# A change to a kernel

A Trainium2 kernel in Tile for eight cores. Each change is traced through the code before it is run; then its result is given, and at the end why.

## The inputs

From the reference program:

~~~python
kernel_name = 'mk_seq_preln_d1_jaxref_r4_31269d'
~~~

The reference program's inputs, by name, type and shape, before any split over the cores:

~~~text
L0_attn_hidden_states: bfloat16 [1, 2048, 1024]
L0_attn_wq: bfloat16 [1024, 1024]
L0_attn_bq: bfloat16 [1024]
L0_attn_wk: bfloat16 [1024, 1024]
L0_attn_bk: bfloat16 [1024]
L0_attn_wv: bfloat16 [1024, 1024]
L0_attn_bv: bfloat16 [1024]
L0_attn_wl: bfloat16 [1024, 1024]
L0_attn_bl: bfloat16 [1024]
L0_ffn_w1: bfloat16 [2752, 1024]
L0_ffn_w2: bfloat16 [2752, 1024]
L0_ffn_w3: bfloat16 [1024, 2752]
~~~

## The kernel

This version passes the check below. Lines that stand in the diff are not repeated here, as marked.

~~~python
from contextlib import ExitStack
from concourse import bass, mybir
# ... lines 3 to 8 stand in the diff
AX = mybir.AxisListType
AXES = ("core_a", "core_b", "hbm")
GROUPS = [list(range(8))]
NF4 = [-1.0, -0.6961928009986877, -0.5250730514526367, -0.39491748809814453, -0.28444138169288635,
       -0.18477343022823334, -0.09105003625154495, 0.0, 0.07958029955625534, 0.16093020141124725,
# ... lines 14 to 22 stand in the diff
        "L0_attn_wq": (None, AXES),
        "L0_attn_wk": (None, AXES),
# ... lines 25 to 31 stand in the diff
    x_in = ins["L0_attn_hidden_states"][0]
    wqkv = [ins["L0_attn_wq"], ins["L0_attn_wk"], ins["L0_attn_wv"]]
# ... lines 34 to 39 stand in the diff
        const = es.enter_context(tc.sbuf_pool(name="const", bufs=1))
        qp = es.enter_context(tc.sbuf_pool(name="quant", bufs=1))
        psA = es.enter_context(tc.psum_pool(name="psA", bufs=1))
# ... lines 43 to 206 stand in the diff
                for j in range(4):
# ... lines 208 to 258 stand in the diff
                gu = psM.tile([128, 2, 256], F32, name="gu", tag="pm")
                for s in range(2):
                    for k in range(8):
                        nc.tensor.matmul(gu[0:m, s, :], w12T[c][:, k, o + s * m:o + s * m + m], x2T[:, k, :],
# ... lines 263 to 322 stand in the diff
~~~

## The check

Each version is built for the chip and then run in the instruction-level simulator with its race detector on. The run must end, and the outputs must be finite and agree with the reference within bounds. A version can fail by a data race, a semaphore race, a deadlock, NaN or inf, wrong values, a read of memory that it has not written, or a refusal by the build. The simulator fills memory that was never written with NaN and refuses most reads of bytes that still belong to an earlier tile. Tile gives a tile its slot at its first write; tiles of one tag take their slots in the order in which the code first writes them, while other ready work may be reordered; a deadlock over slots is found when the kernel is built.

## Change 1, to the kernel above

~~~diff
--- before.py
+++ after.py
@@ -3,6 +3,7 @@
 from concourse.masks import make_identity
 F32 = mybir.dt.float32
 BF16 = mybir.dt.bfloat16
+FP16 = mybir.dt.float16
 I16 = mybir.dt.int16
 ALU = mybir.AluOpType
 ACT = mybir.ActivationFunctionType
@@ -14,9 +15,15 @@
        0.24611230194568634, 0.33791524171829224, 0.44070982933044434, 0.5626170039176941,
        0.7229568362236023, 1.0]
 QS = 32767.0
-CS = 16384.0
-W12_CHUNKS = [(0, 6), (6, 11), (11, 16), (16, 22)]
-W3_CHUNKS = [(0, 12), (12, 22)]
+U = 1.125 / 4096.0
+ACT_STEPS = [14, 0, 13, 1, 12, 2]
+DVE_STEPS = [7, 6, 8, 5, 9, 4, 10, 3, 11]
+W12 = [(0, 3), (3, 7), (7, 10), (10, 14), (14, 18), (18, 22)]
+W3 = [(0, 0, 6), (0, 6, 11), (1, 0, 6), (1, 6, 11)]
+NMAX = 1024
+def fp16(v):
+    import struct
+    return struct.unpack("e", struct.pack("e", v))[0]
 def input_shard_spec():
     return {
         "L0_attn_hidden_states": (None, AXES, None),
@@ -25,7 +32,6 @@
         "L0_attn_wv": (None, AXES),
         "L0_ffn_w1": (None, AXES),
         "L0_ffn_w2": (None, AXES),
-        "L0_ffn_w3": (AXES, None),
     }
 def kernel(tc, ins, outs):
     nc = tc.nc
@@ -34,6 +40,7 @@
     bqkv = [ins["L0_attn_bq"], ins["L0_attn_bk"], ins["L0_attn_bv"]]
     w1, w2, w3 = ins["L0_ffn_w1"], ins["L0_ffn_w2"], ins["L0_ffn_w3"]
     out = outs[0]
+    pid = nc.sync.partition_id()
     es = ExitStack()
     with es:
         big = es.enter_context(tc.sbuf_pool(name="big", bufs=1, reuse_waits="tile"))
@@ -43,164 +50,269 @@
         psM = es.enter_context(tc.psum_pool(name="psM", bufs=2))
         psT = es.enter_context(tc.psum_pool(name="psT", bufs=2))
         XB = 49152
+        ncol = [(t1 - t0) * 256 - (128 if t1 == 22 else 0) for t0, t1 in W12]
         wqkvT = big.tile([128, 8, 3072], BF16, name="wqkvT", offset=0)
-        n0 = [(t1 - t0) * 256 - (128 if t1 == 22 else 0) for t0, t1 in W12_CHUNKS]
-        w12T = [None] * 4
-        w12T[0] = big.tile([128, 8, n0[0]], BF16, name="w12T0", offset=XB)
-        w12T[1] = big.tile([128, 8, n0[1]], BF16, name="w12T1", offset=XB + 16 * n0[0])
+        w12T = [None] * len(W12)
+        off = XB
+        for c in range(3):
+            w12T[c] = big.tile([128, 8, ncol[c]], BF16, name=f"w12T{c}", offset=off)
+            off += 16 * ncol[c]
+        keep = es.enter_context(tc.sbuf_pool(name="keep", bufs=1))
+        apool_es = ExitStack()
+        ap = apool_es.enter_context(tc.sbuf_pool(name="attn", bufs=1))
+        x = ap.tile([128, 2, 1024], BF16, name="x")
+        wraw = ap.tile([128, 3, 1024], BF16, name="wraw", tag="U")
+        nc.sync.dma_start(out=x[:, 0, :], in_=x_in[0:128, :])
+        for i in range(3):
+            nc.sync.dma_start(out=wraw[:, i, :].rearrange("p (t c) -> p t c", c=128),
+                              in_=wqkv[i].rearrange("(t p) c -> p t c", p=128))
+            if i == 0:
+                nc.sync.dma_start(out=x[:, 1, :], in_=x_in[128:256, :])
+        raws = {}
+        def load(c, eng):
+            if c < len(W12):
+                t0, t1 = W12[c]
+                raw = qp.tile([128, NMAX], BF16, name=f"raw{c}", tag="raw", bufs=2)
+                full = min(t1, 21)
+                dst = raw[:, 0:(full - t0) * 256].rearrange("p (t s c) -> p t s c", s=2, c=128)
+                for s, w in enumerate((w1, w2)):
+                    eng.dma_start(out=dst[:, :, s, :], in_=w[t0 * 128:full * 128, :].rearrange("(t p) c -> p t c", p=128))
+                    if t1 == 22:
+                        eng.dma_start(out=raw[64 * s:64 * s + 64, (21 - t0) * 256:(21 - t0) * 256 + 128],
+                                      in_=w[2688:2752, :])
+            else:
+                b, j0, j1 = W3[c - len(W12)]
+                raw = qp.tile([128, NMAX], BF16, name=f"raw{c}", tag="raw", bufs=2)
+                if j1 == 11:
+                    nc.vector.memset(raw[64:128, (11 - j0) * 128 - 64:(11 - j0) * 128], 0.0)
+                rows = w3[bass.ds(pid * 64 + b * 512, 64), :]
+                for a in range(2):
+                    e = min(a * 1408 + j1 * 128, 2752)
+                    s = a * 1408 + j0 * 128
+                    nc.sync.dma_start(out=raw[64 * a:64 * a + 64, 0:e - s], in_=rows[:, s:e])
+            raws[c] = raw
+        load(0, nc.sync)
+        load(1, nc.sync)
+        biasp = ap.tile([128, 3072], BF16, name="biasp")
+        nc.gpsimd.memset(biasp[:], 0.0)
         ident = const.tile([128, 128], BF16, name="ident")
         make_identity(nc, ident[:])
         ones = const.tile([128, 128], BF16, name="ones")
         nc.gpsimd.memset(ones[:], 1.0)
-        keep = es.enter_context(tc.sbuf_pool(name="keep", bufs=1))
-        apool_es = ExitStack()
-        ap = apool_es.enter_context(tc.sbuf_pool(name="attn", bufs=1))
-        x = ap.tile([128, 2, 1024], BF16, name="x", tag="x")
-        for T in range(2):
-            nc.sync.dma_start(out=x[:, T, :], in_=x_in[T * 128:(T + 1) * 128, :])
-        wraw = []
-        for i in range(3):
-            t = ap.tile([128, 8, 128], BF16, name=f"wraw{i}", tag="wraw", bufs=2)
-            nc.sync.dma_start(out=t[:], in_=wqkv[i].rearrange("(t p) c -> p t c", p=128))
-            wraw.append(t)
-        biasp = ap.tile([128, 3072], BF16, name="biasp")
-        nc.gpsimd.memset(biasp[:], 0.0)
         for i in range(3):
             nc.sync.dma_start(out=biasp[0:1, i * 1024:(i + 1) * 1024], in_=bqkv[i][:].unsqueeze(0))
-        def load_w12(c):
-            t0, t1 = W12_CHUNKS[c]
-            raw = qp.tile([128, 1536], BF16, name=f"raw{c}", tag="raw", bufs=2)
-            v = raw[:, 0:n0[c]].rearrange("p (t s c) -> p t s c", s=2, c=128) if t1 < 22 else None
-            full = t1 if t1 < 22 else 21
-            for s, w in enumerate((w1, w2)):
-                if t1 < 22:
-                    dst = v[:, :, s, :]
-                else:
-                    dst = raw[:, 0:(21 - t0) * 256].rearrange("p (t s c) -> p t s c", s=2, c=128)[:, :, s, :]
-                nc.sync.dma_start(out=dst, in_=w[t0 * 128:full * 128, :].rearrange("(t p) c -> p t c", p=128))
-                if t1 == 22:
-                    nc.sync.dma_start(out=raw[64 * s:64 * s + 64, (21 - t0) * 256:(21 - t0) * 256 + 128],
-                                      in_=w[2688:2752, :])
-            return raw
-        def load_w3(c):
-            t0, t1 = W3_CHUNKS[c]
-            e = min(t1 * 128, 2752)
-            raw = qp.tile([128, 1536], BF16, name=f"raw3{c}", tag="raw", bufs=2)
-            nc.sync.dma_start(out=raw[:, 0:e - t0 * 128], in_=w3[:, t0 * 128:e])
-            return raw
+        nbias = const.tile([128, len(ACT_STEPS)], F32, name="nbias")
+        step_w = const.tile([128, len(ACT_STEPS) + 1, 128], FP16, name="step_w")
+        offset = 0.0
+        half = []
+        for j, k in enumerate(ACT_STEPS):
+            h = fp16((NF4[k + 1] - NF4[k]) * 0.5)
+            half.append(h)
+            offset += h if k >= 7 else -h
+            nc.gpsimd.memset(nbias[:, j:j + 1], -(NF4[k] + NF4[k + 1]) * 0.5 * QS)
+        def step_consts():
+            for j, h in enumerate(half + [U]):
+                nc.vector.tensor_scalar(step_w[:, j, :], ident[:], h, None, op0=ALU.mult)
         def transpose_cols(src, n, dst):
             g = 0
             while g < n:
                 w = min(1024, n - g)
                 pt = psT.tile([128, 1024], BF16, name="pt", tag="pt")
                 for b in range(0, w, 128):
-                    k = min(128, w - b)
-                    nc.tensor.transpose(pt[0:k, b:b + 128], src[:, g + b:g + b + k], ident[:])
-                if w % 128 == 0:
-                    nc.scalar.copy(dst[:, g:g + w], pt[:, 0:w])
-                else:
-                    f = w - w % 128
-                    if f:
-                        nc.scalar.copy(dst[:, g:g + f], pt[:, 0:f])
-                    nc.scalar.copy(dst[0:w - f, g + f:g + f + 128], pt[0:w - f, f:f + 128])
+                    nc.tensor.transpose(pt[:, b:b + 128], src[:, g + b:g + b + 128], ident[:])
+                nc.scalar.copy(dst[:, g:g + w], pt[:, 0:w])
                 g += w
-        def quantize(raw, n, res):
-            nb = n // 64
-            am = qp.tile([128, 24], F32, name="am", tag="am", bufs=2)
-            z = qp.tile([128, 24], F32, name="z", tag="z", bufs=2)
-            r = qp.tile([128, 24], F32, name="r", tag="r", bufs=2)
-            rv = raw[:, 0:n].rearrange("p (b e) -> p b e", e=64)
-            nc.vector.tensor_reduce(am[:, 0:nb], rv, axis=AX.X, op=ALU.max, apply_absolute_value=True)
-            nc.vector.tensor_scalar(z[:, 0:nb], am[:, 0:nb], 0.0, None, op0=ALU.is_equal)
-            nc.vector.tensor_tensor(z[:, 0:nb], z[:, 0:nb], am[:, 0:nb], op=ALU.add)
-            nc.vector.reciprocal(r[:, 0:nb], z[:, 0:nb])
-            q = qp.tile([128, 1536], I16, name="q", tag="q", bufs=1)
-            nc.vector.scalar_tensor_tensor(
-                q[:, 0:n].rearrange("p (b e) -> p b e", e=64), rv, QS,
-                r[:, 0:nb].unsqueeze(2).to_broadcast([128, nb, 64]), op0=ALU.mult, op1=ALU.mult)
-            acc = qp.tile([128, 1536], I16, name="acc", tag="acc", bufs=2)
-            for k in range(15):
-                b = (NF4[k] + NF4[k + 1]) * 0.5 * QS
-                d = float(round(NF4[k + 1] * CS) - round(NF4[k] * CS))
-                m = acc if k == 0 else qp.tile([128, 1536], I16, name="m", tag="m", bufs=3)
-                if k >= 7:
-                    nc.vector.tensor_scalar(m[:, 0:n], q[:, 0:n], b, d, op0=ALU.is_gt, op1=ALU.mult)
-                else:
-                    nc.vector.tensor_scalar(m[:, 0:n], q[:, 0:n], b, -d, op0=ALU.is_le, op1=ALU.mult)
-                if k:
-                    nc.vector.tensor_tensor(acc[:, 0:n], acc[:, 0:n], m[:, 0:n], op=ALU.add)
-            nc.vector.scalar_tensor_tensor(
-                res[:, 0:n].rearrange("p (b e) -> p b e", e=64),
-                acc[:, 0:n].rearrange("p (b e) -> p b e", e=64), 1.0 / CS,
-                am[:, 0:nb].unsqueeze(2).to_broadcast([128, nb, 64]), op0=ALU.mult, op1=ALU.mult)
-        wst = ap.tile([128, 3072], BF16, name="wst")
-        for i in range(3):
-            transpose_cols(wraw[i][:].rearrange("p t c -> p (t c)"), 1024, wst[:, i * 1024:(i + 1) * 1024])
-        c1 = tc.collective(replica_groups=GROUPS, sems=5, shared_outs=[wqkvT[:], w12T[0][:], w12T[1][:]])
-        cc = es_c1 = ExitStack()
-        cc = es_c1.enter_context(c1)
-        for i in range(3):
-            inc = cc.remote_dma_broadcast_einops(
-                wqkvT[:, :, i * 1024:(i + 1) * 1024], wst[:, i * 1024:(i + 1) * 1024], remote_sem=cc.sems[i],
-                repeat="R p f -> S p R f")
-            cc.wait_inc(cc.sems[i], inc, acquire=[wqkvT[:, :, i * 1024:(i + 1) * 1024]])
-        def layernorm(src, dst):
+        def ln_T(src, T):
             st = ap.tile([128, 2, 6], F32, name="st", tag="st", bufs=2)
             for h in range(2):
                 nc.vector.bn_stats(st[:, h, :], src[:, h * 512:(h + 1) * 512])
             mv = ap.tile([128, 2], F32, name="mv", tag="mv", bufs=2)
             nc.vector.bn_aggr(mv[:], st[:])
             rs = ap.tile([128, 1], F32, name="rs", tag="rs", bufs=2)
-            nc.scalar.activation(rs[:], mv[:, 1:2], ACT.Sqrt, bias=eps[:], scale=1.0)
-            nc.vector.reciprocal(rs[:], rs[:])
-            nc.vector.tensor_scalar(dst, src, mv[:, 0:1], rs[:], op0=ALU.subtract, op1=ALU.mult)
-        eps = const.tile([128, 1], F32, name="eps")
-        nc.vector.memset(eps[:], 1e-5)
-        xT = ap.tile([128, 8, 256], BF16, name="xT", tag="xT")
-        xTv = ap.tile([128, 8, 256], BF16, name="xTv", tag="xTv")
-        def ln_T(src, T):
+            nc.gpsimd.tensor_scalar(rs[:], mv[:, 1:2], 1e-5, -0.5, op0=ALU.add, op1=ALU.pow)
             xn = ap.tile([128, 1024], BF16, name="xn", tag="xn", bufs=2)
-            layernorm(src, xn[:])
+            nc.vector.tensor_scalar(xn[:], src, mv[:, 0:1], rs[:], op0=ALU.subtract, op1=ALU.mult)
             pt = psT.tile([128, 1024], BF16, name="pt", tag="pt")
             for k in range(8):
                 nc.tensor.transpose(pt[:, k * 128:(k + 1) * 128], xn[:, k * 128:(k + 1) * 128], ident[:])
             return pt
+        xT = ap.tile([128, 8, 256], BF16, name="xT")
+        xTv = ap.tile([128, 8, 256], BF16, name="xTv")
+        wst = ap.tile([128, 3072], BF16, name="wst", tag="wst")
+        col1 = ExitStack()
+        cc = col1.enter_context(tc.collective(replica_groups=GROUPS, sems=6,
+                                              shared_outs=[wqkvT[:]] + [w12T[c][:] for c in range(3)]))
+        def send(cc, sem, dst, src):
+            inc = cc.remote_dma_broadcast_einops(dst, src, remote_sem=sem, repeat="R p f -> S p R f")
+            cc.wait_inc(sem, inc, acquire=[dst])
+        def share_qkv(i):
+            transpose_cols(wraw[:, i, :], 1024, wst[:, i * 1024:(i + 1) * 1024])
+            send(cc, cc.sems[i], wqkvT[:, :, i * 1024:(i + 1) * 1024], wst[:, i * 1024:(i + 1) * 1024])
         for T in range(2):
             pt = ln_T(x[:, T, :], T)
             nc.scalar.copy(xT[:, :, T * 128:(T + 1) * 128], pt[:].rearrange("p (k t) -> p k t", k=8))
-            for k in range(8):
-                nc.vector.tensor_copy(
-                    xTv[:, k, T * 128:(T + 1) * 128].rearrange("p (c n) -> p c n", c=4),
-                    pt[:, k * 128:(k + 1) * 128].rearrange("p (n c) -> p c n", c=4))
-        xp = ap.tile([128, 2, 1024], BF16, name="xp", tag="x")
-        for T in range(2):
-            v = x_in[T * 128:(T + 1) * 128, :].rearrange("(n g c) e -> g c n e", n=8, g=4, c=4)
-            for g in range(4):
-                for c in range(4):
-                    nc.sync.dma_start(out=xp[32 * g + 8 * c:32 * g + 8 * c + 8, T, :], in_=v[g, c])
+            nc.scalar.copy(
+                xTv[:, :, T * 128:(T + 1) * 128].rearrange("p k (c n) -> p k c n", c=4),
+                pt[:].rearrange("p (k n c) -> p k c n", k=8, c=4))
+            share_qkv(T)
+        share_qkv(2)
+        step_consts()
+        GATE = [0]
+        sent = [0]
+        ccs = {}
+        w3T = [None] * len(W3)
+        n3 = [(j1 - j0) * 128 for _, j0, j1 in W3]
+        NCH = len(W12) + len(W3)
+        def quant_stream():
+            state = {}
+            colls = {0: col1}
+            ccs[0] = (cc, 3)
+            def finish_mm(c):
+                n, acc, sg, am, res = state[c]
+                nb = n // 64
+                for p0 in range(0, n, 512):
+                    w = min(512, n - p0)
+                    ps = psT.tile([128, 512], F32, name="qs", tag="pt")
+                    nc.tensor.matmul(ps[:, 0:w], step_w[:, len(ACT_STEPS), :], acc[:, p0:p0 + w], start=True, stop=False)
+                    for j in range(len(ACT_STEPS)):
+                        nc.tensor.matmul(ps[:, 0:w], step_w[:, j, :], sg[:, j, p0:p0 + w],
+                                         start=False, stop=(j == len(ACT_STEPS) - 1))
+                    b0, b1 = p0 // 64, (p0 + w) // 64
+                    nc.vector.scalar_tensor_tensor(
+                        res[:, p0:p0 + w].rearrange("p (b e) -> p b e", e=64),
+                        ps[:, 0:w].rearrange("p (b e) -> p b e", e=64), offset,
+                        am[:, b0:b1].unsqueeze(2).to_broadcast([128, b1 - b0, 64]), op0=ALU.add, op1=ALU.mult)
+                    yield 0.6
+            def finish_send(c):
+                n, acc, sg, am, res = state.pop(c)
+                stg = qp.tile([128, NMAX], BF16, name="stg", tag="stg", bufs=2)
+                transpose_cols(res, n, stg)
+                if c == 3:
+                    while GATE[0] < 1:
+                        yield None
+                    colls[0].close()
+                    o = 0
+                    for k in range(3, 6):
+                        w12T[k] = big.tile([128, 8, ncol[k]], BF16, name=f"w12T{k}", offset=o)
+                        o += 16 * ncol[k]
+                    colls[0] = ExitStack()
+                    ccs[0] = (colls[0].enter_context(tc.collective(
+                        replica_groups=GROUPS, sems=3, shared_outs=[w12T[k][:] for k in range(3, 6)])), 0)
+                if c == 6:
+                    while GATE[0] < 2:
+                        yield None
+                    colls[0].close()
+                    o = XB
+                    for k in range(4):
+                        w3T[k] = big.tile([128, 8, n3[k]], BF16, name=f"w3T{k}", offset=o)
+                        o += 16 * n3[k]
+                    colls[0] = ExitStack()
+                    ccs[0] = (colls[0].enter_context(tc.collective(
+                        replica_groups=GROUPS, sems=4, shared_outs=[t[:] for t in w3T])), 0)
+                cl, s = ccs[0]
+                dst = w12T[c] if c < 6 else w3T[c - 6]
+                send(cl, cl.sems[s], dst[:], stg[:, 0:n])
+                ccs[0] = (cl, s + 1)
+                sent[0] = c + 1
+                if c == NCH - 1:
+                    colls[0].close()
+            for c in range(NCH):
+                n = ncol[c] if c < 6 else n3[c - 6]
+                nb = n // 64
+                raw = raws.pop(c)
+                rv = raw[:, 0:n].rearrange("p (b e) -> p b e", e=64)
+                tr = qp.tile([128, NMAX // 64, 32], BF16, name="tr", tag="m", bufs=3)
+                nc.vector.tensor_tensor(tr[:, 0:nb, :], rv[:, :, 0:32], rv[:, :, 32:64], op=ALU.abs_max)
+                nc.vector.tensor_tensor(tr[:, 0:nb, 0:16], tr[:, 0:nb, 0:16], tr[:, 0:nb, 16:32], op=ALU.max)
+                am = qp.tile([128, NMAX // 64], F32, name="am", tag="am", bufs=2)
+                nc.vector.tensor_reduce(am[:, 0:nb], tr[:, 0:nb, 0:16], axis=AX.X, op=ALU.max)
+                yield 1.2
+                z = qp.tile([128, NMAX // 64], F32, name="z", tag="z", bufs=2)
+                r = qp.tile([128, NMAX // 64], F32, name="r", tag="r", bufs=2)
+                nc.vector.tensor_scalar(z[:, 0:nb], am[:, 0:nb], 0.0, None, op0=ALU.is_equal)
+                nc.vector.tensor_tensor(z[:, 0:nb], z[:, 0:nb], am[:, 0:nb], op=ALU.add)
+                nc.vector.reciprocal(r[:, 0:nb], z[:, 0:nb])
+                q = qp.tile([128, NMAX], I16, name="q", tag="q", bufs=1)
+                nc.vector.scalar_tensor_tensor(
+                    q[:, 0:n].rearrange("p (b e) -> p b e", e=64), rv, QS,
+                    r[:, 0:nb].unsqueeze(2).to_broadcast([128, nb, 64]), op0=ALU.mult, op1=ALU.mult)
+                yield 1.5
+                if c + 2 < NCH:
+                    load(c + 2, nc.sync)
+                acc = qp.tile([128, NMAX], FP16, name="acc", tag="acc", bufs=2)
+                def dve_step(i):
+                    k = DVE_STEPS[i]
+                    b = (NF4[k] + NF4[k + 1]) * 0.5 * QS
+                    d = float(round(NF4[k + 1] / U) - round(NF4[k] / U))
+                    m = acc if i == 0 else qp.tile([128, NMAX], FP16, name="m", tag="m", bufs=3)
+                    if k >= 7:
+                        nc.vector.tensor_scalar(m[:, 0:n], q[:, 0:n], b, d, op0=ALU.is_gt, op1=ALU.mult)
+                    else:
+                        nc.vector.tensor_scalar(m[:, 0:n], q[:, 0:n], b, -d, op0=ALU.is_le, op1=ALU.mult)
+                    if i:
+                        nc.vector.tensor_tensor(acc[:, 0:n], acc[:, 0:n], m[:, 0:n], op=ALU.add)
+                def act_step(j):
+                    nc.scalar.activation(sg[:, j, 0:n], q[:, 0:n], ACT.Sign, bias=nbias[:, j:j + 1], scale=1.0)
+                for i in range(3):
+                    dve_step(i)
+                    yield 0.9
+                if c:
+                    yield from finish_mm(c - 1)
+                sg = qp.tile([128, len(ACT_STEPS), NMAX], FP16, name="sg", tag="sg", bufs=1)
+                act_step(0)
+                act_step(1)
+                for i in range(3, 5):
+                    dve_step(i)
+                    yield 0.9
+                if c:
+                    yield from finish_send(c - 1)
+                for j in range(2, 6):
+                    act_step(j)
+                for i in range(5, 9):
+                    dve_step(i)
+                    yield 0.9
+                res = qp.tile([128, NMAX], BF16, name="res", tag="res", bufs=1)
+                state[c] = (n, acc, sg, am, res)
+            yield from finish_mm(NCH - 1)
+            yield from finish_send(NCH - 1)
+        stream = quant_stream()
+        def pump(us):
+            while us > 0:
+                try:
+                    v = next(stream)
+                except StopIteration:
+                    return
+                if v is None:
+                    return
+                us -= v
+        def pump_sent(k):
+            while sent[0] < k:
+                v = next(stream)
+                assert v is not None
         x1 = keep.tile([128, 2, 1024], F32, name="x1")
         x2T = keep.tile([128, 8, 256], BF16, name="x2T")
-        def attention(T):
-            qkv = []
+        def qkv_proj(T, qkv):
             for i in range(3):
-                y = ap.tile([128, 1024], BF16, name=f"qkv{i}", tag=f"qkv{i}")
                 for h in range(2):
                     pm = psM.tile([128, 512], F32, name="pm", tag="pm")
-                    off = i * 1024 + h * 512
+                    o = i * 1024 + h * 512
                     for k in range(8):
                         lhs = (xTv if i == 2 else xT)[:, k, T * 128:(T + 1) * 128]
-                        nc.tensor.matmul(pm[:], lhs, wqkvT[:, k, off:off + 512], start=(k == 0), stop=False)
-                    nc.tensor.matmul(pm[:], ones[:], biasp[:, off:off + 512], start=False, stop=True)
-                    nc.scalar.copy(y[:, h * 512:(h + 1) * 512], pm[:])
-                qkv.append(y)
+                        nc.tensor.matmul(pm[:], lhs, wqkvT[:, k, o:o + 512], start=(k == 0), stop=False)
+                    nc.tensor.matmul(pm[:], ones[:], biasp[:, o:o + 512], start=False, stop=True)
+                    nc.scalar.copy(qkv[:, i, h * 512:(h + 1) * 512], pm[:])
+                yield
+        def to_heads(qkv):
             qT = ap.tile([128, 32, 32], BF16, name="qT", tag="qT")
             kT = ap.tile([128, 32, 32], BF16, name="kT", tag="kT")
             vT = ap.tile([128, 32, 33], BF16, name="vT", tag="vT")
-            nc.vector.transpose(qT[:].rearrange("p i h -> p h i"), qkv[0][:].rearrange("p (h d) -> p h d", d=32))
-            nc.vector.transpose(kT[:].rearrange("p i h -> p h i"), qkv[1][:].rearrange("p (h d) -> p h d", d=32))
             nc.gpsimd.memset(vT[:, :, 32:33], 1.0)
+            nc.vector.transpose(qT[:].rearrange("p i h -> p h i"), qkv[:, 0, :].rearrange("p (h d) -> p h d", d=32))
+            nc.vector.transpose(kT[:].rearrange("p i h -> p h i"), qkv[:, 1, :].rearrange("p (h d) -> p h d", d=32))
             nc.vector.transpose(vT[:, :, 0:32].rearrange("p n d -> p d n"),
-                                qkv[2][:].rearrange("p (t d) -> p d t", d=32))
+                                qkv[:, 2, :].rearrange("p (t d) -> p d t", d=32))
+            return qT, kT, vT
+        def scores(qT, kT):
             S = psA.tile([128, 4, 512], F32, name="S", tag="A")
             for i in range(32):
                 c, i4 = i % 4, i // 4
@@ -208,51 +320,83 @@
                     nc.tensor.matmul(S[32 * c:32 * c + 32, j, i4 * 32:i4 * 32 + 32],
                                      qT[32 * j:32 * j + 32, i, :], kT[32 * j:32 * j + 32, i, :],
                                      start=True, stop=True, tile_position=(32 * j, 32 * c))
+            return S
+        def softmax(S):
             Sv = S[:, :, 0:256].rearrange("p j (i t) -> p j i t", t=32)
             mx = ap.tile([128, 4, 8], F32, name="mx", tag="mx")
             nc.vector.tensor_reduce(mx[:], Sv, axis=AX.X, op=ALU.max)
-            sd = ap.tile([128, 4, 8, 32], F32, name="sd", tag="sd")
-            nc.vector.tensor_tensor(sd[:], Sv, mx[:].unsqueeze(3).to_broadcast([128, 4, 8, 32]), op=ALU.subtract)
-            P = ap.tile([128, 32, 32], BF16, name="P", tag="P")
-            nc.scalar.activation(P[:].rearrange("p n t -> p (n t)"), sd[:].rearrange("p j i t -> p (j i t)"),
-                                 ACT.Exp, scale=32.0 ** -0.5)
-            PT = ap.tile([128, 32, 32], BF16, name="PT", tag="PT")
-            nc.vector.transpose(PT[:], P[:])
+            sp = ap.tile([128, 3072], BF16, name="sp", tag="U")
+            sd = sp[:, 0:2048].bitcast(F32)
+            P = sp[:, 2048:3072]
+            nc.vector.tensor_tensor(sd.rearrange("p (j i t) -> p j i t", j=4, t=32), Sv,
+                                    mx[:].unsqueeze(3).to_broadcast([128, 4, 8, 32]), op=ALU.subtract)
+            nc.scalar.activation(P, sd, ACT.Exp, scale=32.0 ** -0.5)
+            return P
+        def context(PT, vT):
             O = psA.tile([128, 4, 512], F32, name="O", tag="A")
-            for n in range(32):
-                g, n4 = n % 4, n // 4
-                for c in range(4):
-                    nc.tensor.matmul(O[32 * g:32 * g + 32, c, n4 * 33:n4 * 33 + 33],
-                                     PT[32 * c:32 * c + 32, n, :], vT[32 * c:32 * c + 32, n, :],
-                                     start=True, stop=True, tile_position=(32 * c, 32 * g))
-            Ov = O[:, :, 0:264].rearrange("p c (n e) -> p c n e", e=33)
+            for i4 in range(8):
+                for j in range(4):
+                    n = 8 * j + i4
+                    for c in range(4):
+                        nc.tensor.matmul(O[32 * j:32 * j + 32, c, i4 * 33:i4 * 33 + 33],
+                                         PT[32 * c:32 * c + 32, n, :], vT[32 * c:32 * c + 32, n, :],
+                                         start=True, stop=True, tile_position=(32 * c, 32 * j))
+            return O
+        def residual(T, O):
+            Ov = O[:, :, 0:264].rearrange("p c (i e) -> p c i e", e=33)
             rz = ap.tile([128, 4, 8], F32, name="rz", tag="rz")
             nc.vector.reciprocal(rz[:], Ov[:, :, :, 32])
             ctx = ap.tile([128, 32, 32], BF16, name="ctx", tag="ctx")
-            nc.vector.tensor_tensor(ctx[:].rearrange("p (c n) d -> p c n d", c=4), Ov[:, :, :, 0:32],
+            nc.vector.tensor_tensor(ctx[:].rearrange("p (i c) d -> p c i d", c=4), Ov[:, :, :, 0:32],
                                     rz[:].unsqueeze(3).to_broadcast([128, 4, 8, 32]), op=ALU.mult)
             ctxT = ap.tile([128, 1024], BF16, name="ctxT", tag="ctxT")
             nc.vector.transpose(ctxT[:].rearrange("p (h d) -> p d h", d=32), ctx[:].rearrange("p m d -> p d m"))
-            nc.vector.tensor_tensor(x1[:, T, :], xp[:, T, :], ctxT[:], op=ALU.add)
+            nc.vector.tensor_tensor(x1[:, T, :], x[:, T, :], ctxT[:], op=ALU.add)
             pt = ln_T(x1[:, T, :], T)
             nc.scalar.copy(x2T[:, :, T * 128:(T + 1) * 128], pt[:].rearrange("p (k t) -> p k t", k=8))
-        for T in range(2):
-            attention(T)
-        def send(cc, sem, dst, src):
-            inc = cc.remote_dma_broadcast_einops(dst, src, remote_sem=sem, repeat="R p f -> S p R f")
-            cc.wait_inc(sem, inc, acquire=[dst])
-        def do_w12(c, cc, sem):
-            raw = load_w12(c)
-            res = qp.tile([128, 1536], BF16, name="res", tag="res", bufs=1)
-            quantize(raw, n0[c], res)
-            stg = qp.tile([128, 1536], BF16, name="stg", tag="stg", bufs=2)
-            transpose_cols(res, n0[c], stg)
-            send(cc, sem, w12T[c][:], stg[:, 0:n0[c]])
+        def transposeP(P):
+            PT = ap.tile([128, 32, 32], BF16, name="PT", tag="PT")
+            nc.vector.transpose(PT[:].rearrange("p a b -> p (a b)"), P)
+            return PT
+        pump(12)
+        qkv0 = ap.tile([128, 3, 1024], BF16, name="qkv0", tag="wst")
+        for _ in qkv_proj(0, qkv0):
+            pump(4.5)
+        h0 = to_heads(qkv0)
+        S0 = scores(h0[0], h0[1])
+        qkv1 = ap.tile([128, 3, 1024], BF16, name="qkv1", tag="wst")
+        it = qkv_proj(1, qkv1)
+        next(it)
+        pump(3)
+        P0 = softmax(S0)
+        next(it)
+        pump(1.5)
+        PT0 = transposeP(P0)
+        for _ in it:
+            pass
+        pump(9)
+        O0 = context(PT0, h0[2])
+        h1 = to_heads(qkv1)
+        pump(2)
+        residual(0, O0)
+        S1 = scores(h1[0], h1[1])
+        pump(4)
+        P1 = softmax(S1)
+        pump(1.5)
+        PT1 = transposeP(P1)
+        O1 = context(PT1, h1[2])
+        pump(4)
+        residual(1, O1)
+        GATE[0] = 1
         apool_es.close()
         ap2 = es.enter_context(tc.sbuf_pool(name="ffn", bufs=1, reuse_waits="tile"))
         hT = ap2.tile([128, 22, 256], BF16, name="hT")
-        def ffn1(c):
-            t0, t1 = W12_CHUNKS[c]
+        pend = []
+        def mults():
+            m, t, sl, gu = pend.pop(0)
+            nc.vector.tensor_tensor(hT[0:m, t, :], sl[0:m], gu[0:m, 1, :], op=ALU.mult)
+        def ffn1(c, fill):
+            t0, t1 = W12[c]
             for t in range(t0, t1):
                 m = 128 if t < 21 else 64
                 o = (t - t0) * 256
@@ -263,60 +407,47 @@
                                          start=(k == 0), stop=(k == 7))
                 sl = ap2.tile([128, 256], F32, name="sl", tag="sl", bufs=2)
                 nc.scalar.activation(sl[0:m], gu[0:m, 0, :], ACT.Silu)
-                nc.vector.tensor_tensor(hT[0:m, t, :], sl[0:m], gu[0:m, 1, :], op=ALU.mult)
-        do_w12(0, cc, cc.sems[3])
-        do_w12(1, cc, cc.sems[4])
-        es_c1.close()
-        ffn1(0)
-        w12T[2] = big.tile([128, 8, n0[2]], BF16, name="w12T2", offset=0)
-        w12T[3] = big.tile([128, 8, n0[3]], BF16, name="w12T3", offset=16 * n0[2])
-        with tc.collective(replica_groups=GROUPS, sems=2, shared_outs=[w12T[2][:], w12T[3][:]]) as cc:
-            do_w12(2, cc, cc.sems[0])
-            ffn1(1)
-            do_w12(3, cc, cc.sems[1])
-        ffn1(2)
-        w3T = [None] * 2
-        nb3 = [t1 * 128 - t0 * 128 if t1 < 22 else 2752 - t0 * 128 for t0, t1 in W3_CHUNKS]
-        nt3 = [t1 - t0 for t0, t1 in W3_CHUNKS]
-        w3T[0] = big.tile([128, 8, nt3[0] * 128], BF16, name="w3T0", offset=XB)
-        w3T[1] = big.tile([128, 8, nt3[1] * 128], BF16, name="w3T1", offset=XB + 16 * n0[0])
+                pend.append((m, t, sl, gu))
+                pump(fill)
+                mults()
+        for c in range(6):
+            pump_sent(c + 1)
+            ffn1(c, 1.8)
+            if c == 2:
+                GATE[0] = 2
         y = psA.tile([128, 4, 512], F32, name="y", tag="A")
-        def do_w3(c, cc, sem):
-            raw = load_w3(c)
-            res = qp.tile([128, 1536], BF16, name="res", tag="res", bufs=1)
-            quantize(raw, nb3[c], res)
-            stg = qp.tile([128, 1536], BF16, name="stg", tag="stg", bufs=2)
-            if c == 1:
-                nc.vector.memset(stg[64:128, nt3[c] * 128 - 128:nt3[c] * 128], 0.0)
-            transpose_cols(res, nb3[c], stg)
-            send(cc, sem, w3T[c][:], stg[:, 0:nt3[c] * 128])
-        def ffn2(c):
-            t0, t1 = W3_CHUNKS[c]
-            for t in range(t0, t1):
-                m = 128 if t < 21 else 64
+        def ffn2(k):
+            b, j0, j1 = W3[k]
+            for j in range(j0, j1):
+                for a in range(2):
+                    t = 11 * a + j
+                    m = 128 if t < 21 else 64
+                    for T in range(2):
+                        nc.tensor.matmul(
+                            y[:, 2 * T + b, :], hT[0:m, t, T * 128:(T + 1) * 128],
+                            w3T[k][0:m, :, (j - j0) * 128 + a * 64:(j - j0) * 128 + a * 64 + 64],
+                            start=(j == 0 and a == 0), stop=(j == 10 and a == 1))
+                pump(1.0)
+        ysb = ap2.tile([128, 2, 2, 512], BF16, name="ysb")
+        pump_sent(7)
+        ffn2(0)
+        pump_sent(8)
+        ffn2(1)
+        pump_sent(9)
+        ffn2(2)
+        pump_sent(10)
+        pump(100)
+        every = [big.tile([128, 8, 1024], BF16, name=f"every{T}", offset=16384 * T) for T in range(2)]
+        with tc.collective(replica_groups=GROUPS, sems=2, shared_outs=[every[0][:], every[1][:]]) as cc2:
+            for b in range(2):
+                if b == 1:
+                    ffn2(3)
                 for T in range(2):
-                    for h in range(2):
-                        nc.tensor.matmul(
-                            y[:, T * 2 + h, :], hT[0:m, t, T * 128:(T + 1) * 128],
-                            w3T[c][0:m, 4 * h:4 * h + 4, (t - t0) * 128:(t - t0 + 1) * 128],
-                            start=(t == 0), stop=(t == 21))
-        with tc.collective(replica_groups=GROUPS, sems=2, shared_outs=[w3T[0][:], w3T[1][:]]) as cc:
-            do_w3(0, cc, cc.sems[0])
-            ffn1(3)
-            ffn2(0)
-            do_w3(1, cc, cc.sems[1])
-            ffn2(1)
-        ysb = ap2.tile([128, 2, 1024], BF16, name="ysb")
-        every = [big.tile([128, 8, 1024], BF16, name=f"every{T}", offset=16384 * T) for T in range(2)]
-        with tc.collective(replica_groups=GROUPS, sems=2, shared_outs=[every[0][:], every[1][:]]) as cc:
-            for T in range(2):
-                nc.vector.tensor_tensor(ysb[:, T, :], x1[:, T, :],
-                                        y[:, 2 * T:2 * T + 2, :].rearrange("p a b -> p (a b)"), op=ALU.add)
-                send(cc, cc.sems[T], every[T][:], ysb[:, T, :])
-        ov = out[0].rearrange("(r T n g c) e -> T g c n r e", r=8, T=2, n=8, g=4, c=4)
-        for T in range(2):
-            for g in range(4):
-                for c in range(4):
-                    p = 32 * g + 8 * c
-                    eng = nc.sync if (g * 4 + c) % 2 == 0 else nc.scalar
-                    eng.dma_start(out=ov[T, g, c], in_=every[T][p:p + 8, :, :])
+                    nc.vector.tensor_tensor(ysb[:, b, T, :], x1[:, T, b * 512:(b + 1) * 512], y[:, 2 * T + b, :],
+                                            op=ALU.add)
+                send(cc2, cc2.sems[b], every[b][:], ysb[:, b, :, :].rearrange("p t e -> p (t e)"))
+                ov = out[0].rearrange("(r T p) (b e) -> b p r T e", r=8, T=2, b=2)[b]
+                ev = every[b][:].rearrange("p r (T e) -> p r T e", T=2)
+                for r in range(0, 8, 2):
+                    eng = nc.sync if r % 4 == 0 else nc.scalar
+                    eng.dma_start(out=ov[:, r:r + 2], in_=ev[:, r:r + 2])
~~~

### Trace

1. The diff, hunk by hunk.
 - Imports and constants: FP16, `U`, the step lists, six W12 chunks, four W3 chunks, `NMAX`, `fp16()`.
 - Shard spec: w3 loses its entry. `pid` comes from `nc.sync.partition_id()`.
 - Setup: `big` offsets, `raw` loads (tag raw, 2 slots), `step_w`, `nbias`, `ln_T`, the first collective with 6 semaphores.
 - `quant_stream`: tags m, am, z, r, q, acc, sg, res, stg; PSUM tag pt; collectives with 3 and 4 semaphores; `GATE`, `sent`.
 - Attention split into parts: tags wst, U and A are shared; new token order.
 - FFN: `pend`, `pump_sent`, `ffn2` on split columns, output send by halves.

2. Memory of `big`. `wqkvT` takes 0..49152. Columns per W12 chunk are 768, 1024, 768, 1024, 1024, 896. The first three end at 49152+40960=90112. Chunks 3 to 5 take 0..47104, inside the old `wqkvT`. w3T has 768+640+768+640=2816 columns, 45056 bytes, ending at 94208, which is 4096 past the first extent. Is the pool's size frozen earlier? `const` and `qp` also receive new tags after later pools open, in both versions, so sizes are not taken at opening. Total: big 94208, const about 2400, qp about 35700 (sg is 12288), keep 12288, attn about 47500, together about 192,100. The Trainium skill's SBUF page gives about 208 KiB usable, so it fits. PSUM: psA 4 banks, psM 2, psT 2 (`qs` is 2 KiB, as `pt` is): eight.

3. Slots in the stream. `load(0)` and `load(1)` fill both raw slots; `load(c + 2)` follows the `q` write, the last read of raw c. `acc` and `am` of chunk c are written while c-1 is unfinished: two slots each. c-2 is finished, because `finish_mm(c - 2)` ran in chunk c-1. `sg` and `res` have one slot: `sg` is first written by `act_step(0)` after `finish_mm(c - 1)`, and `res` is first written in `finish_mm(c)`, after `finish_send(c - 1)` transposed the old one. `tr` is dead before the m tiles rotate. No slot cycle appears.

4. Quantizer values. For k>=7 the step is h*(sign+1), for k<7 h*(sign-1); `offset += h if k >= 7 else -h` carries the constants. The DVE steps are 3 to 11. The largest positive sum is about 0.4407/U = 1604 and the negative about 1438, both below 2048, so FP16 integers are exact. U = 1.125*2^-12 is exact in FP16, and `step_w` rounds nothing more. Biases are non-integers, so Sign never meets zero on integer q. For q=0 the terms cancel `offset`. Rounding is at most U/2, about 1.4e-4 times the block maximum, small. A zero block has am=0, so res=0.

5. Operands. `qs` accumulates with start on the U matmul and stop on the last j, FP16 by FP16 into FP32. The scalar_tensor_tensor reads one PSUM tensor. `abs_max`/`max` into BF16 only select values. The GPSIMD `pow` works on SBUF `mv` and `rs`, not PSUM. Whether Pool accepts pow is not stated by the Trainium skill; nothing printed contradicts it.

6. Generator control. Could `pump_sent(10)` meet StopIteration, which only `pump` catches? `finish_send(9)` has no yield, so its `next` ends the stream. At minimum after `pump_sent(9)`, the stream stands after `dve_step(5)` of c=9. Left: three 0.9 yields, two 0.6 yields (640 columns), then the end. `ffn2(2)` calls `pump(1.0)` six times: first takes 0.9+0.9, second 0.9+0.6, third 0.6 and then the end, caught. So `sent` is 10 before `pump_sent(10)`, and the loop there does not run. The cost list closes it.

7. Gates. The assert in `pump_sent` fails on None. None comes at c==3 with GATE<1, but GATE is 1 before any `pump_sent`; and at c==6 with GATE<2, when `sent` is already 6, so `pump_sent(1..6)` never runs on it, and GATE is 2 before `pump_sent(7)`. Semaphores: first collective uses 0,1,2 for qkv and 3,4,5 for chunks 0..2; second 0..2; third 0..3. All are within the counts, one per transfer.

8. Reuse of space. w12T3..5 are made after GATE 1, when all reads of `wqkvT` are written; w3T after GATE 2, when `ffn1(0..2)` are written; `every` at 0..32768 after `ffn1(5)`. Each overlay belongs to a new collective naming it in `shared_outs`, opened after the old one closes. The collective's internals are not printed.

9. Attention tags. `wst`, `qkv0`, `qkv1` share one slot: wst is last read by the sends, before qkv0; `to_heads(qkv0)` is written before `qkv_proj(1, qkv1)` starts. Tag A: `softmax(S0)` precedes `context`, `residual(0, O0)` precedes `scores` for S1. `to_heads(qkv1)` rewrites vT after `context(PT0, h0[2])`. Tag U: `wraw`, then sp twice; `transposeP(P0)` precedes the second.

10. Token order, checked by indices. S row 32c+h, bank j, i4 is token 32j+4i4+c. P's flat block is n=8j+i4. xTv puts token 4n+c at 32c+n, so vT block n is token 4(8j+i4)+c, the same. O at quadrant j, bank c, i4 then gives `ctx` index 4i4+c, and the transpose restores row 32j+4i4+c. So `x[:, T, :]` in native order is right, and `xp` is no longer needed. Bank c of O is written only from row tile 32c, and bank j of S only from row tile 32j, which meets the Trainium skill's PSUM rule on row tiles.

11. w3. Biases have no visible spec entry yet are read as full 1024 vectors, so no entry means replicated, and w3 is full. Rows pid*64+b*512 land on partitions 64a; columns start at a*1408+j0*128. For a=1, j1=11 the DMA gives 576 columns and the memset fills 576..640. After transposition, w3T column 64a+r of rank R is output column b*512+64R+r, as `ffn2` slices it: 8*64=512 per bank. This needs pid to equal the collective's rank; GROUPS is range(8), consistent, though the mapping is not printed. t=11a+j, with t=21 limited to 64 rows. Start at j=0,a=0 and stop at j=10,a=1 fall once per bank.

12. FFN and output. Only one `gu` waits in `pend`, with two pm slots, and `pump` uses no psM. The first half reads banks 0 and 2 of y while `ffn2(3)` writes 1 and 3. The output view (r T p) merges r and T; `ev` matches ysb's (t e).

13. Weighing. The riskiest new accesses are the w3 overlay past the old `big` extent and the pid-indexed w3 read; lazy pool sizing and the 64R column formula close them as far as printed. The stream's end is closed by step 6. Residual doubt lies in Pool pow and in builder rules not shown. The forecast is a pass.

Verdict before the run: it passes the check (chance of passing: 75 in 100).

### Result

The version was refused by the build.

~~~text
AssertionError: tensor_scalar on nc.gpsimd: op0=add and op1=pow must each be one of bypass, add, subtract, mult, max, min, is_equal, is_gt, is_ge, is_le, is_lt, the Pool engine's TENSOR_SCALAR op set (neuron-cc: NCC_IXCG966 "Instruction engine check failed (Pool)"; a bit-vector op pair is a Vector-engine-only form there, NCC_IBIR766). not_equal and the bit-vector ops run on nc.vector.tensor_scalar; divide, pow, mod and abs_max on neither engine's tensor_scalar
~~~

## Trying a fix

The message refuses a `tensor_scalar` on `nc.gpsimd` with op0=add and op1=pow, since pow is outside the Pool op set. One printed line has that pair: in `ln_T`, `rs` is computed from `mv[:, 1:2]` with 1e-5 and -0.5. The change put it there in place of the `ACT.Sqrt` activation and the Vector reciprocal, and dropped the tile `eps`. The first `ln_T` call is traced before the quantizer stream, so the build stops there. The message bars pow from Vector `tensor_scalar` too, so renaming the engine cannot help. A repair must supply 1/sqrt(var + 1e-5) from permitted operations: the former pair does, with `eps` back. No other printed `tensor_scalar` uses a barred op; `abs_max` stands in a `tensor_tensor`, which the message does not name.

~~~diff
--- before.py
+++ after.py
@@ -102,4 +102,6 @@
         for i in range(3):
             nc.sync.dma_start(out=biasp[0:1, i * 1024:(i + 1) * 1024], in_=bqkv[i][:].unsqueeze(0))
+        eps = const.tile([128, 1], F32, name="eps")
+        nc.vector.memset(eps[:], 1e-5)
         nbias = const.tile([128, len(ACT_STEPS)], F32, name="nbias")
         step_w = const.tile([128, len(ACT_STEPS) + 1, 128], FP16, name="step_w")
@@ -130,5 +132,6 @@
             nc.vector.bn_aggr(mv[:], st[:])
             rs = ap.tile([128, 1], F32, name="rs", tag="rs", bufs=2)
-            nc.gpsimd.tensor_scalar(rs[:], mv[:, 1:2], 1e-5, -0.5, op0=ALU.add, op1=ALU.pow)
+            nc.scalar.activation(rs[:], mv[:, 1:2], ACT.Sqrt, bias=eps[:], scale=1.0)
+            nc.vector.reciprocal(rs[:], rs[:])
             xn = ap.tile([128, 1024], BF16, name="xn", tag="xn", bufs=2)
             nc.vector.tensor_scalar(xn[:], src, mv[:, 0:1], rs[:], op0=ALU.subtract, op1=ALU.mult)
~~~

The activation and the reciprocal are the forms that the passing kernel used, and `eps` is written before any `ln_T` call. It adds one small const tile beside a total that has room. The build stopped early, so later lines are untested: `abs_max` in `tensor_tensor`, the `pid` slice of `w3`, the collectives opened inside the generator and the overlays in `big`. One of these may hide a second fault, which keeps the chance moderate. Chance of passing: 66 in 100.

The patched version stopped with an error in the simulator.

~~~text
concourse.bass_interp.WorkerFailure: Worker process crashed during simulation: 1 (exit code 1), 2 (exit code 1), 3 (exit code 1), 4 (exit code 1), 5 (exit code 1), 6 (exit code 1), 7 (exit code 1), 8 (exit code 1)
Worker 1 raised NotImplementedError: DVE TensorTensor wait:S[DMAHW5_88]>=16 out=[dt.bfloat16@tr_252_set:[[512, 128], [1, 384]]] in=[dt.bfloat16@raw0_131_set:[[1024, 128], [64, 12], [1, 32]], dt.bfloat16@raw0_131_set+32:[[1024, 128], [64, 12], [1, 32]]] op=AluOpType.abs_max  update:S[DVE_88]++1 layer=timed_kernel: abs_max has no VectorE implementation on trn2 (neuron-cc rejects it); use GpSimd
(The other workers' errors are in this exception's `raised`, and on stderr.)
~~~

### A second try, on top of the first

The run shows that the first fault is gone: the build went through, and another fault that it hid now shows in the simulator. Worker 1 names a Vector TensorTensor with `abs_max`, output `tr`, inputs `raw0` at element offsets 0 and 32, 12 blocks of 32, and says that VectorE has no such operation on trn2. That is the first fold in `quant_stream`, which the change put in place of one `tensor_reduce` with `apply_absolute_value=True`; chunk 0 has 768 columns, hence 12 blocks. A repair must supply the largest absolute value of each 64-element block. The second fold, a plain max, is right only on absolute values. The former reduction over `rv` gives the same `am` in a form already proven, so both folds and `tr` go; GpSimd, which the message suggests, would be an untried form here.

~~~diff
--- before.py
+++ after.py
@@ -225,9 +225,6 @@
                 raw = raws.pop(c)
                 rv = raw[:, 0:n].rearrange("p (b e) -> p b e", e=64)
-                tr = qp.tile([128, NMAX // 64, 32], BF16, name="tr", tag="m", bufs=3)
-                nc.vector.tensor_tensor(tr[:, 0:nb, :], rv[:, :, 0:32], rv[:, :, 32:64], op=ALU.abs_max)
-                nc.vector.tensor_tensor(tr[:, 0:nb, 0:16], tr[:, 0:nb, 0:16], tr[:, 0:nb, 16:32], op=ALU.max)
                 am = qp.tile([128, NMAX // 64], F32, name="am", tag="am", bufs=2)
-                nc.vector.tensor_reduce(am[:, 0:nb], tr[:, 0:nb, 0:16], axis=AX.X, op=ALU.max)
+                nc.vector.tensor_reduce(am[:, 0:nb], rv, axis=AX.X, op=ALU.max, apply_absolute_value=True)
                 yield 1.2
                 z = qp.tile([128, NMAX // 64], F32, name="z", tag="z", bufs=2)
~~~

The reduction has the operands and flags of the version that passed, and `am` keeps its values, so the refused operation is gone. `tr` only borrowed tag m, whose three slots now serve the step tiles alone, and no space is added. The build with its slot check already went through. What remains unseen is the rest of the simulation: races on the overlays in `big`, the `pid` rows of `w3` and the final values. Chance of passing: 77 in 100.

The patched version passed the check.

The run confirms both repairs together: the first was built in the earlier run, and this one ended within the bounds, though not on a chip. The patch cures both faults for the check and adds no order. It gives up two parts of the change: `rs` on Pool, since `ACT.Sqrt` is back on ScalarE, and the halving folds before the block reduction. The place to mend in order to keep a fold is the `abs_max` line; the second message suggests GpSimd, and no run shown tested that.

## Why change 1 failed

The operator sets of the engines decide both faults, and the messages state them. A Pool `tensor_scalar` takes only the listed arithmetic and comparisons in either op slot, so the place of its operands in SBUF is not enough. VectorE has no `abs_max` on trn2 for the two-tensor form; that is a rule of its own, which the first message, about `tensor_scalar`, does not give.

Before the change neither rule was touched. `layernorm` took the root with `ACT.Sqrt` and then `nc.vector.reciprocal`, and `quantize` got its absolute maximum from the flag `apply_absolute_value=True` of a max reduction. The second fault stayed hidden because the build had stopped at the first.

On a chip. The build refuses this version, so no program exists and nothing reaches a chip.

The trace in hindsight. Step 5 went wrong twice. It reached the exact line, "The GPSIMD `pow` works on SBUF `mv` and `rs`, not PSUM", found no statement on whether Pool accepts `pow`, and went on because "nothing printed contradicts it". That closed a legality question on the absence of a rule. The diff gave a warning: it removed `ACT.Sqrt` and brought in an op that no printed line of the old code applies on any engine. Step 13 named Pool `pow` as residual doubt but ranked the w3 overlay above it.

Step 5 also accepted `abs_max` on the ground that it only selects values, which is a test of the result and not of legality. The run of the first try showed that it is a fault of its own, and step 13 did not name it.

Step 4's bound, "Rounding is at most U/2", is too small, because it leaves out the FP16 rounding of `h`: at the level 1.0 the two errors add to about 2.1e-4 of the block maximum. That is still small, and the patched version passed with it.

The token-order and stream-control steps do not bear on either fault.

To carry over. When a change brings in an op, check it against the op set of the engine and instruction form that carry it, for each of op0 and op1; an op with no printed support there, such as `pow` on a Pool `tensor_scalar` or `abs_max` on a Vector `tensor_tensor`, is an open question, which only a stated rule or an accepted build and run can close.
